# A change to a kernel

A Trainium2 kernel in Tile for eight cores. Each change is traced through the code before it is run; then its result is given, and at the end why.

## The inputs

From the reference program:

~~~python
kernel_name = 'mk_perceiver_d1_seqx_r2_2c8477'
~~~

The reference program's inputs, by name, type and shape, before any split over the cores:

~~~text
x: bfloat16 [1, 512, 512]
ctx_1024: bfloat16 [1, 8192, 512]
L0_xattn_w_sim: bfloat16 [1536]
L0_xattn_b_sim: bfloat16 [1]
L0_xattn_W_qv: bfloat16 [2048, 512]
L0_xattn_b_qv: bfloat16 [512]
L0_attn_Wq: bfloat16 [512, 1024]
L0_attn_bq: bfloat16 [1024]
L0_attn_Wk: bfloat16 [512, 256]
L0_attn_bk: bfloat16 [256]
L0_attn_Wv: bfloat16 [512, 256]
L0_attn_bv: bfloat16 [256]
L0_attn_Wo: bfloat16 [1024, 512]
L0_attn_bo: bfloat16 [512]
L0_ffn_gate_w: bfloat16 [512, 8]
L0_ffn_sh_gate: bfloat16 [512, 1024]
L0_ffn_sh_up: bfloat16 [512, 1024]
L0_ffn_sh_down: bfloat16 [1024, 512]
L0_ffn_rt_gate: bfloat16 [8, 512, 1024]
L0_ffn_rt_up: bfloat16 [8, 512, 1024]
L0_ffn_rt_down: bfloat16 [8, 1024, 512]
~~~

## The kernel

This version passes the check below. Parts that the changes do not touch are left out, as marked.

~~~python
import numpy as np
import concourse.bass as bass
from concourse import mybir
from contextlib import ExitStack
AX = ("core_a", "core_b", "hbm")
GROUPS = [list(range(8))]
BF = mybir.dt.bfloat16
F32 = mybir.dt.float32
I32 = mybir.dt.int32
ACTF = mybir.ActivationFunctionType
ALU = mybir.AluOpType
AXX = mybir.AxisListType.X
CAP = 128
WARM0 = 8
def input_shard_spec():
    return {
        "ctx_1024": (None, AX, None),
        "L0_ffn_rt_gate": (AX, None, None),
        "L0_ffn_rt_up": (AX, None, None),
        "L0_ffn_rt_down": (AX, None, None),
    }
def _consts():
    p = np.arange(128)
    ident = np.eye(128, dtype=np.float32)
# ... lines 25 to 52 left out
def kernel(tc, ins, outs):
# ... lines 54 to 67 left out
    mm = nc.tensor.matmul
    V, A, G = nc.vector, nc.scalar, nc.gpsimd
    st = ExitStack()
    ET = mybir.EngineType
    with st, tc.manual_schedule(engines={ET.PE, ET.Activation, ET.DVE, ET.SP}):
        sb = st.enter_context(tc.sbuf_pool(name="sb", bufs=1))
# ... lines 74 to 79 left out
        def S(name):
            return ps_s.tile([128, 512], F32, name=name, tag="s")
        def T(name, dt=BF):
            return ps_t.tile([128, 1024 if dt == BF else 512], dt, name=name, tag="t")
        def O(name):
            return ps_o.tile([128, 512], F32, name=name, tag="o")
        dma = nc.sync.dma_start
        xt = [p1.tile([128, 512], BF, name=f"xt{c}") for c in range(4)]
        ct = [p1.tile([128, 2, 512], BF, name=f"ct{j}") for j in range(4)]
        cv = ctx.rearrange("(p j) d -> p j d", j=8)
        identt = sb.tile([128, 128], BF, name="identt")
        w12 = sb.tile([12, 128], BF, name="w12")
# ... lines 92 to 100 left out
        wqv = p1.tile([128, 17, 512], BF, name="wqv")
        wv_v = ins["L0_xattn_W_qv"][:, :].rearrange("(c p) n -> p c n", p=128)
        G.memset(wqv[:, 16, :], 0.0)
        xo = sb.tile([64, 512], BF, name="xo")
        w1b = p1.tile([128, 512], BF, name="w1b")
        cf = sb.tile([128, 144], F32, name="cf")
        cbf = sb.tile([128, 528], BF, name="cbf")
# ... lines 108 to 117 left out
        wkk = sb.tile([128, 5, 256], BF, name="wkk")
        wvv = sb.tile([128, 5, 256], BF, name="wvv")
        wq = sb.tile([128, 5, 1024], BF, name="wq")
        wkr = sb.tile([128, 5, 256], BF, name="wkr")
        wqp = sb.tile([128, 5, 1024], BF, name="wqp")
# ... lines 123 to 126 left out
        rope = sb.tile([128, 257], F32, name="rope")
        dma(out=rope[:], in_=c_rope[bass.ds(pid, 1), :, :].rearrange("a p f -> (a p) f"))
        ropv = rope[:, 0:256].rearrange("p (k s t) -> p k s t", k=2, s=2)
        eid = rope[:, 256:257]
        mrow = sb.tile([128, 128], BF, name="mrow")
        dma(out=mrow[:], in_=c_mask[bass.ds(pid, 1), :, :].rearrange("a p f -> (a p) f"))
        gwb = sb.tile([128, 4, 8], BF, name="gwb")
# ... lines 134 to 137 left out
        wo = sb.tile([128, 9, 512], BF, name="wo")
        G.memset(wo[:, 8, :], 0.0)
        shg = sb.tile([128, 4, 1024], BF, name="shg")
        shu = sb.tile([128, 4, 1024], BF, name="shu")
        shd = sb.tile([128, 8, 512], BF, name="shd")
        rtg = sb.tile([128, 4, 1024], BF, name="rtg")
        rtu = sb.tile([128, 4, 1024], BF, name="rtu")
        rtd = sb.tile([128, 8, 512], BF, name="rtd")
        def load_o():
            wo_v = ins["L0_attn_Wo"][:, :].rearrange("(b h g d) n -> h d b g n", b=2, h=2, g=4)
            for hh in range(2):
                for b in range(2):
                    dma(out=wo[64 * hh : 64 * hh + 64, 4 * b : 4 * b + 4, :], in_=wo_v[hh, :, b])
            dma(out=wo[0:1, 8, :], in_=ins["L0_attn_bo"][None, :])
        def load_m(t_, src):
            dma(out=t_[:], in_=src.rearrange("(c p) n -> p c n", p=128))
        ident = identt[:]
# ... lines 155 to 162 left out
        ones = sb.tile([128, 128], BF, name="ones")
        V.memset(ones[:], 1.0)
        wrm = sb.tile([128, 512], BF, name="wrm")
        V.memset(wrm[:], 0.0)
        def warm(n):
            w_ = S("warm")
            for _ in range(n):
                mm(w_[:, 0:512], lhsT=wrm[:, 0:128], rhs=wrm[:], start=True, stop=True)
        warm(WARM0)
        onesd = sb.tile([128, 128], BF, name="onesd")
        V.memset(onesd[:], 1.0 / 512.0)
        onesf = sb.tile([128, 128], F32, name="onesf")
        V.memset(onesf[:], 1.0)
        epst = sb.tile([128, 1], F32, name="epst")
        V.memset(epst[:], 1e-5)
        wf = sb.tile([128, 3, 4], F32, name="wf")
        w2f, w3f = wf[:, 1, :], wf[:, 2, :]
        gwf = sb.tile([128, 4, 8], F32, name="gwf")
        G.tensor_copy(gwf[:], gwb[:])
        e64 = sb.tile([128, 4, 64], BF, name="e64")
        G.memset(e64[:], 0.0)
        for c in range(4):
            G.tensor_copy(e64[:, c, 16 * c : 16 * c + 16], e16)
        def rstd(out, var, P):
            A.activation(out, var, ACTF.Ln, bias=epst[0:P, :])
            A.activation(out, out, ACTF.Exp, scale=-0.5)
        def ln_stat(src, P, name):
            b6 = wk.tile([P, 6], F32, name=name + "_b6", tag="b6")
            mv = sb.tile([P, 2], F32, name=name + "_mv")
            rs = sb.tile([P, 1], F32, name=name + "_rs")
            V.bn_stats(b6[:], src)
            V.bn_aggr(mv[:], b6[:])
            return mv, rs
        def ln_rs(st_, P=128):
            rstd(st_[1][:], st_[0][:, 1:2], P)
        def ln_norm(dst, src, st_):
            V.tensor_scalar(dst, src, st_[0][:, 0:1], st_[1][:, 0:1], op0=ALU.subtract, op1=ALU.mult)
        hc = [p1.tile([128, 512], BF, name=f"hc{c}") for c in range(4)]
        gT = [p1.tile([128, 4, 256], BF, name=f"gT{h}") for h in range(2)]
        cT = [p1.tile([128, 4, 512], BF, name=f"cT{h}") for h in range(2)]
        def ctx_transpose(j2, pool, engs):
            dst = cT[j2 // 2][:, :, (j2 % 2) * 256 : (j2 % 2) * 256 + 256]
            for q_ in range(2):
                t = pool[0].tile([128, 1024], BF, name="ctp", tag=pool[1])
                for d_ in range(2):
                    for jj in range(2):
                        nc.tensor.transpose(t[:, (d_ * 2 + jj) * 128 : (d_ * 2 + jj + 1) * 128], ct[j2][:, jj, (2 * q_ + d_) * 128 : (2 * q_ + d_) * 128 + 128], ident)
                engs[q_](dst[:, 2 * q_ : 2 * q_ + 2], t[:, 0:512].rearrange("p (d k) -> p d k", d=2))
        def hc_transpose(h):
            for q_ in range(2):
                t = (ps_o if h else ps_s).tile([128, 1024], BF, name="htp", tag="o" if h else "s")
# ... lines 214 to 223 left out
        nmh = sb.tile([128, 4, 2], F32, name="nmh")
        negm = sb.tile([128, 4], F32, name="negm")
        lsum = sb.tile([128, 4], F32, name="lsum")
        lsh = sb.tile([128, 4, 2], F32, name="lsh")
        sts, pts, pTs = {}, {}, {}
        def smax(c, h):
            V.tensor_reduce(nmh[:, c, h : h + 1], sts[c, h][:], axis=AXX, op=ALU.max, negate=True)
        def smm(c, h, red=True):
            s = sts[c, h] = O("s") if c == 2 else S("s")
            for dc in range(4):
                mm(s[:], lhsT=gT[c // 2][:, dc, (c % 2) * 128 : (c % 2) * 128 + 128], rhs=cT[h][:, dc, :], start=(dc == 0), stop=(dc == 3))
            if red:
                smax(c, h)
        def sexp(c):
            V.tensor_tensor(negm[:, c : c + 1], nmh[:, c, 0:1], nmh[:, c, 1:2], op=ALU.min)
            pts[c] = [wk.tile([128, 512], BF, name=f"pt{h}", tag=f"pt{h}") for h in range(2)]
            for h in range(2):
                A.activation(pts[c][h][:], sts[c, h][:], ACTF.Exp, bias=negm[:, c : c + 1], accum_out=lsh[:, c, h : h + 1])
        def ptrans(c):
            pTs[c] = []
            for h, eng in ((0, V.tensor_copy), (1, A.copy)):
                tp = T("ptp")
                for j in range(4):
                    nc.tensor.transpose(tp[:, j * 128 : j * 128 + 128], pts[c][h][:, j * 128 : j * 128 + 128], ident)
                pT = wk.tile([128, 4, 128], BF, name=f"pT{h}", tag=f"pT{h}", bufs=3)
                eng(pT[:].rearrange("p a b -> p (a b)"), tp[:, 0:512])
                pTs[c].append(pT)
        def pv(c, sl=slice(0, 512)):
            o = O("o")
            for j in range(8):
                mm(o[:, 0 : sl.stop - sl.start], lhsT=pTs[c][j // 4][:, j % 4, :], rhs=ct[j // 2][:, j % 2, sl], start=(j == 0), stop=(j == 7))
            return o
        a1 = sb.tile([128, 4], F32, name="a1")
        def a1_dot(c):
            junk = wk.tile([128, 512], BF, name="junk", tag="junk")
            V.scalar_tensor_tensor(junk[:], hc[c][:], 1.0, w1b[:], op0=ALU.mult, op1=ALU.mult, accum_out=a1[:, c : c + 1])
        wqb = sb.tile([128, 8], BF, name="wqb")
        wob = sb.tile([128, 9], BF, name="wob")
        wqs = sb.tile([128, 8], F32, name="wqs")
        wos = sb.tile([128, 9], F32, name="wos")
        def fold_rows(w, n, name, after=None):
            f = p1.tile([128, n, 128], F32, name=name)
            if after is not None:
                G.tensor_copy(f[:, 0, 0:1], after)
            for j in range(0, n, 4):
                e = min(j + 4, n)
                G.tensor_tensor(f[:, j:e], w[:, j:e, 0:128], w[:, j:e, 128:256], op=ALU.add)
                for d in (256, 384):
                    G.tensor_tensor(f[:, j:e], f[:, j:e], w[:, j:e, d : d + 128], op=ALU.add)
            for d in (64, 32):
                G.tensor_tensor(f[:, :, 0:d], f[:, :, 0:d], f[:, :, d : 2 * d], op=ALU.add)
            return f
        def row_sum(k):
            junk = wk.tile([128, 512], BF, name="junka", tag="junka")
            A.activation(junk[:], wo[:, k, :], ACTF.Copy, accum_out=wos[:, k : k + 1])
        def reorder_q(b, h, eng):
            eng(
                wqp[:, :, b * 512 : b * 512 + 512].rearrange("p k (g h d) -> p k h g d", g=4, h=2)[:, :, h],
                wq[:, :, b * 512 + h * 256 : b * 512 + h * 256 + 256].rearrange("p k (g d) -> p k g d", g=4),
            )
        fq = fold_rows(wqv[:, 4:12, :], 8, "fq")
# ... lines 285 to 322 left out
        msend = sb.tile([128, 4], F32, name="msend")
        V.tensor_scalar_mul(msend[:], negm[:], -1.0)
        mall = sb.tile([128, 8, 4], F32, name="mall")
# ... lines 326 to 328 left out
        V.tensor_copy(wo[0:1, 0, 0:1], mall[0:1, 0, 0:1])
        mg = sb.tile([128, 4], F32, name="mg")
        V.tensor_reduce(mg[:], mall[:].rearrange("p r c -> p c r"), axis=AXX, op=ALU.max)
        wgt = sb.tile([128, 4], F32, name="wgt")
# ... lines 333 to 339 left out
        osA = p1.tile([128, 3, 516], BF, name="osA")
        osB = p1.tile([128, 1, 516], BF, name="osB")
        V.tensor_tensor(lsum[:], lsh[:, :, 0], lsh[:, :, 1], op=ALU.add)
        lw = sb.tile([128, 4], F32, name="lw")
        V.tensor_tensor(lw[:], lsum[:], wgt[:], op=ALU.mult)
        V.tensor_scalar_mul(osA[:, 0, 0:512], o0[:], wgt[:, 0:1])
        for os_, sl in ((osA, slice(0, 3)), (osB, slice(3, 4))):
# ... lines 347 to 350 left out
        a1_dot(0)
        o1 = pv(1)
        ptrans(3)
        a1_dot(1)
        a1_dot(2)
        a1_dot(3)
        M = sb.tile([128, 4], F32, name="M")
        V.tensor_tensor(M[:], mg[:], a1[:], op=ALU.add)
        mx1 = sb.tile([128, 1], F32, name="mx1")
        V.tensor_reduce(mx1[:], M[:], axis=AXX, op=ALU.max)
        ln_rs(so, 64)
        V.tensor_reduce(wqs[:], fq[:, :, 0:32], axis=AXX, op=ALU.add)
        V.tensor_scalar_mul(wqb[:], wqs[:], 1.0 / 512.0)
        A.activation(osA[:, 1, 0:512], o1[:], ACTF.Copy, scale=wgt[:, 1:2])
        o2 = pv(2)
        V.tensor_scalar_mul(osA[:, 2, 0:512], o2[:], wgt[:, 2:3])
        tm = T("mxT", F32)
        nc.tensor.transpose(tm[0:1, 0:128], mx1[:], identf)
        o3a = pv(3, slice(0, 256))
        o3b = pv(3, slice(256, 512))
        mxp = sb.tile([128, 1], F32, name="mxp")
        G.memset(mxp[:], 0.0)
        V.tensor_reduce(mxp[0:1, :], tm[0:1, 0:128], axis=AXX, op=ALU.max)
        hco = sb.tile([64, 512], BF, name="hco")
# ... lines 375 to 377 left out
        fT = sb.tile([128, 17, 64], BF, name="fT")
        G.memset(fT[:, 16, :], 1.0)
        tT = T("hcoT")
        for dc in range(4):
# ... lines 382 to 385 left out
        nmx = sb.tile([128, 1], F32, name="nmx")
        V.tensor_scalar_mul(nmx[:], t[:, 0:1], -1.0)
        eb = sb.tile([128, 4], BF, name="eb")
        A.activation(eb[:], M[:], ACTF.Exp, bias=nmx[:, 0:1])
        mps = O("mps")
        x1ps = O("x1ps")
        def mean1(stop):
            for k in range(4, 12):
                mm(mps[:, 0:64], lhsT=wqb[:, k - 4 : k - 3].to_broadcast([128, 128]), rhs=fT[:, k, :], start=False, stop=(stop and k == 11), skip_group_check=True)
# ... lines 395 to 398 left out
        def x1_part(ks, last=False):
            for k in ks:
                for n in range(4):
                    mm(x1ps[:, n * 64 : n * 64 + 64], lhsT=wqv[:, k, n * 128 : n * 128 + 128], rhs=fT[:, k, :], start=False, stop=(last and k == 11), skip_group_check=True)
        reorder_q(0, 0, A.copy)
        reorder_q(0, 1, A.copy)
        orA = p1.tile([128, 3, 516], BF, name="orA")
        orB = p1.tile([128, 1, 516], BF, name="orB")
        with tc.collective(replica_groups=GROUPS, shared_outs=[orA[:], orB[:]], sems=2) as cc:
            SZ = {"S": 8, "R": 8, "q": 16}
            incA = cc.remote_dma_broadcast_einops(orA[:], osA[:], remote_sem=cc.sems[0], rearrange="R (S q) c f -> S (R q) c f", sizes=SZ)
            incB = cc.remote_dma_broadcast_einops(orB[:], osB[:], remote_sem=cc.sems[1], rearrange="R (S q) c f -> S (R q) c f", sizes=SZ)
            cc.wait_inc(cc.sems[0], incA, acquire=[orA[:]])
            cc.wait_inc(cc.sems[1], incB, acquire=[orB[:]])
        x1_part([16, 0, 1])
        t = T("hb", F32)
        for dc in range(4):
            for c in range(4):
                mm(t[:, dc : dc + 1], lhsT=hc[c][:, dc * 128 : dc * 128 + 128], rhs=eb[:, c : c + 1], start=(c == 0), stop=(c == 3))
        for c in range(4):
            mm(t[:, 4:5], lhsT=ones[:], rhs=eb[:, c : c + 1], start=(c == 0), stop=(c == 3))
        re = sb.tile([128, 1], F32, name="re")
        V.reciprocal(re[:], t[:, 4:5])
        hcbar = sb.tile([128, 4], F32, name="hcbar")
        V.tensor_scalar_mul(hcbar[:], t[:, 0:4], re[:, 0:1])
        G.tensor_tensor(fT[:, 12:16, :], fT[:, 0:4, :], hcbar[:].unsqueeze(2).to_broadcast([128, 4, 64]), op=ALU.mult)
        hqp = [T("hq", F32), S("hq3")]
        rl = sb.tile([128, 64], F32, name="rl")
        def hq_mm(cs):
            for c in cs:
                or_ = orB[:, 0] if c == 3 else orA[:, c]
                hq = hqp[c // 3]
                for u_ in range(2):
                    mm(hq[:, 256 + 16 * c : 272 + 16 * c], lhsT=or_[:, 512 + u_ : 513 + u_].to_broadcast([128, 128]), rhs=e16, start=(u_ == 0), stop=(u_ == 1))
                for dc in range(4):
                    mm(hq[:, dc * 64 + c * 16 : dc * 64 + c * 16 + 16], lhsT=or_[:, dc * 128 : dc * 128 + 128], rhs=e16, start=True, stop=True)
        def hq_norm(n_, h):
            sl = slice(48, 64) if h else slice(0, 48)
            w_ = sl.stop - sl.start
            hqv = hqp[h][:, 0:256].rearrange("p (d t) -> p d t", d=4)
            if n_ == 0:
                V.reciprocal(rl[:, sl], hqp[h][:, 256 + sl.start : 256 + sl.stop])
            elif n_ == 1:
                V.tensor_tensor(fT[:, 4:8, sl], hqv[:, :, sl], rl[:, sl].unsqueeze(1).to_broadcast([128, 4, w_]), op=ALU.mult)
            else:
                V.tensor_tensor(fT[:, 8:12, sl], fT[:, 4:8, sl], fT[:, 0:4, sl], op=ALU.mult)
        hq_mm((0, 1, 2))
        hq_mm((3,))
        for n_ in range(3):
            for h in range(2):
                hq_norm(n_, h)
        fo = fold_rows(wo[:, 0:4, :], 4, "fo", orB[:, 0, 0:1])
        x1_part([2, 3])
        x1_part([12, 13, 14, 15])
        warm(2)
        x1b = sb.tile([128, 256], BF, name="x1b")
        A.copy(x1b[:], x1ps[:, 0:256])
        for dc in range(4):
            mm(mps[:, 0:64], lhsT=onesd[:], rhs=x1b[:, dc * 64 : dc * 64 + 64], start=(dc == 0), stop=False, skip_group_check=True)
        A.copy(shg[0:1, 2, 0:1], orB[0:1, 0, 0:1])
        dma(out=shg[:, 2:4], in_=shg_v[:, 2:4])
        load_m(shu, ins["L0_ffn_sh_up"][:, :])
        row_sum(4)
        row_sum(5)
        mean_s = sb.tile([128, 64], F32, name="mean_s")
        x1_part(range(4, 8))
        x1_part(range(8, 10))
        mean1(True)
        A.copy(mean_s[:], mps[:, 0:64])
        row_sum(6)
        x1_part(range(10, 12), True)
        def rs_cols(d, name, nw):
            sq = sb.tile([128, 256], BF, name=name + "sq")
            V.tensor_tensor(sq[:], d[:].rearrange("p c t -> p (c t)"), d[:].rearrange("p c t -> p (c t)"), op=ALU.mult)
            t = T(name + "st", F32)
            warm(2)
            for dc in range(4):
                mm(t[:, 0:64], lhsT=onesd[:], rhs=sq[:, dc * 64 : dc * 64 + 64], start=(dc == 0), stop=(dc == 3))
            warm(nw)
            rs = sb.tile([128, 64], F32, name=name + "rs")
            rstd(rs[:], t[:, 0:64], 128)
            return rs[:].unsqueeze(1).to_broadcast([128, 4, 64])
        d1 = sb.tile([128, 4, 64], F32, name="d1")
        V.tensor_tensor(d1[:], x1ps[:, 0:256].rearrange("p (c t) -> p c t", c=4), mean_s[:].unsqueeze(1).to_broadcast([128, 4, 64]), op=ALU.subtract)
        rs1 = rs_cols(d1, "l1", 1)
        x1s = sb.tile([128, 256], F32, name="x1s")
        A.copy(x1s[:], x1ps[:, 0:256])
        row_sum(7)
        row_sum(8)
        reorder_q(1, 0, V.tensor_copy)
        reorder_q(1, 1, V.tensor_copy)
        x1T = sb.tile([128, 5, 64], BF, name="x1T")
        G.memset(x1T[:, 4, :], 1.0)
        V.tensor_tensor(x1T[:, 0:4, :], d1[:], rs1, op=ALU.mult)
        V.tensor_reduce(wos[:, 0:4], fo[:, :, 0:32], axis=AXX, op=ALU.add)
        G.tensor_scalar_mul(wob[:], wos[:], 1.0 / 512.0)
        ks = wkk[:].rearrange("p k (h two r) -> p (k h) two r", two=2, r=32)
# ... lines 496 to 498 left out
        KO = [4, 0, 1, 2, 3]
        kps = [O("kps"), T("kps1", F32)]
        qrp_ = [S("qrp0"), S("qrp1")]
        qps_ = [S("qps0"), S("qps1")]
        def k_mm(kcs):
            for r, w_ in ((0, wkk), (1, wkr)):
                for b in range(2):
                    for kc in kcs:
                        mm(kps[r][:, b * 64 : b * 64 + 64], lhsT=w_[:, kc, b * 128 : b * 128 + 128], rhs=x1T[:, kc, :], start=(kc == 4 and b == 0), stop=(kc == 3), skip_group_check=True)
        def q_mm(kcs):
            for b in range(2):
                for g in range(4):
                    for kc in kcs:
                        mm(qps_[b][:, g * 64 : g * 64 + 64], lhsT=wqp[:, kc, (b * 4 + g) * 128 : (b * 4 + g) * 128 + 128], rhs=x1T[:, kc, :], start=(kc == 4 and g == 0), stop=(kc == 3), skip_group_check=True)
        k_mm((4,))
        q_mm((4,))
        k_mm(range(4))
        ksend = sb.tile([128, 2, 64], BF, name="ksend")
        vsend = sb.tile([64, 256], BF, name="vsend")
        k1_ = sb.tile([128, 2, 64], F32, name="k1_")
        k2_ = sb.tile([128, 2, 64], F32, name="k2_")
        kv_ = [kp[:, 0:128].rearrange("p (b t) -> p b t", b=2) for kp in kps]
        V.tensor_tensor(k1_[:], kv_[0], ropv[:, 0, 0, :].unsqueeze(1).to_broadcast([128, 2, 64]), op=ALU.mult)
        V.tensor_tensor(k2_[:], kv_[1], ropv[:, 0, 1, :].unsqueeze(1).to_broadcast([128, 2, 64]), op=ALU.mult)
        V.tensor_tensor(ksend[:], k1_[:], k2_[:], op=ALU.add)
        qb = sb.tile([128, 2, 4, 2, 4, 16], BF, name="qb")
        G.memset(qb[:], 0.0)
        qs = sb.tile([128, 2, 256], BF, name="qs")
        qc = sb.tile([128, 2, 256], BF, name="qc")
        q_mm(range(4))
        vps = O("vps")
        def v_mm(ns):
            for n_ in ns:
                mm(vps[0:64, 0:256], lhsT=x1T[:, KO[n_], :], rhs=wvv[:, KO[n_], :], start=(n_ == 0), stop=(n_ == 4))
        for b in range(2):
            for dst, r in ((qc, 0), (qs, 1)):
                V.tensor_tensor(dst[:, b].rearrange("p (g t) -> p g t", g=4), qps_[b][:, 0:256].rearrange("p (g t) -> p g t", g=4), ropv[:, 1, r, :].unsqueeze(1).to_broadcast([128, 4, 64]), op=ALU.mult)
# ... lines 536 to 541 left out
        kall = sb.tile([128, 8, 128], BF, name="kall")
        vall = sb.tile([128, 4, 256], BF, name="vall")
# ... lines 544 to 548 left out
        def at_a(c):
            n = (c + 1) * 128
            for b in range(2):
                s = sat[c, b] = S("sa")
                mm(s[:, c * 128 : n], lhsT=expd, rhs=mrow[:], start=True, stop=False, skip_group_check=True)
                mm(s[:, 0:n], lhsT=qb[:, b, c].rearrange("p h g q -> p (h g q)"), rhs=kview[:, b, 0 : c + 1], start=False, stop=True, skip_group_check=True)
# ... lines 555 to 563 left out
        ot = sb.tile([128, 2, 4, 64], BF, name="ot")
# ... lines 565 to 567 left out
        la0 = [sb.tile([128, 2], F32, name=f"la0_{c}") for c in range(2)]
        def at_b(c):
            n = (c + 1) * 128
            pat[c] = [wk.tile([128, 512], BF, name=f"p_{b}", tag=f"p_{b}", bufs=3) for b in range(2)]
            nms = []
            for b in range(2):
                nm = wk.tile([128, 1], F32, name="nm", tag="nm", bufs=4)
# ... lines 575 to 581 left out
        def at_n(c):
            n = (c + 1) * 128
            V.reciprocal(la0[c][:], la0[c][:])
            for b in range(2):
                V.tensor_scalar_mul(pat[c][b][:, 0:n], pat[c][b][:, 0:n], la0[c][:, b : b + 1])
        def at_c(c):
            n = (c + 1) * 128
            PTt[c] = []
            for b in range(2):
                tp = T("ptt")
                PT = wk.tile([128, 4, 128], BF, name=f"PT{b}", tag=f"PT{b}", bufs=3)
# ... lines 593 to 599 left out
                PTt[c].append(PT)
        def at_d(c, av, la, c0, w_):
            for b in range(2):
                for hh in range(2):
                    sl = slice(64 * hh, 64 * hh + 64)
                    for dst, is_l in ((la, True), (av, False)) if la is not None else ((av, False),):
                        dv = dst[sl, 0 : 8 * w_].rearrange("p (b g c q) -> p b c g q", b=2, g=4, q=16)[:, b, c - c0]
                        for k in range(c + 1):
                            rhs = PTt[c][b][:, k, hh * 64 : hh * 64 + 64].rearrange("p (g q) -> p g q", g=4)
                            lhsT = ones[:, 0:64] if is_l else vall[:, k, (2 * b + hh) * 64 : (2 * b + hh) * 64 + 64]
                            mm(dv, lhsT=lhsT, rhs=rhs, start=(k == 0), stop=(k == c), skip_group_check=True)
        rla = sb.tile([128, 256], F32, name="rla")
# ... lines 612 to 634 left out
        warm(3)
        x2ps = S("x2ps")
# ... lines 637 to 641 left out
        g1 = sb.tile([128, 4, 64], F32, name="g1")
# ... lines 643 to 648 left out
        d2 = sb.tile([128, 4, 64], F32, name="d2")
        V.tensor_tensor(d2[:], x2ps[:, 0:256].rearrange("p (c t) -> p c t", c=4), g1[:], op=ALU.add)
        es1.close()
        p3 = st.enter_context(tc.sbuf_pool(name="p3", bufs=1, reuse_waits="tile"))
        rs2 = rs_cols(d2, "l2", 4)
        xnb = p3.tile([128, 4, 64], BF, name="xnb")
        for h_ in range(2):
            V.tensor_tensor(xnb[:, 2 * h_ : 2 * h_ + 2], d2[:, 2 * h_ : 2 * h_ + 2], rs2[:, 0:2], op=ALU.mult)
        xnf = p3.tile([128, 4, 64], F32, name="xnf")
        G.tensor_tensor(xnf[:], d2[:], rs2, op=ALU.mult)
        A.preload_act_table_set("silu_and_others")
        xrow = [p3.tile([64, 256], BF, name=f"xrow{h_}") for h_ in range(2)]
        for h_ in range(2):
            t = T("xnr")
            for dc in range(2):
                nc.tensor.transpose(t[0:64, dc * 128 : dc * 128 + 128], xnb[:, 2 * h_ + dc, :], ident)
            V.tensor_copy(xrow[h_][:], t[0:64, 0:256])
        sg, su = O("sg"), O("su")
        def shared_in(ps_, w_, i0, i1):
            for i in range(i0, i1):
                for dc in range(4):
                    mm(ps_[:, i * 64 : i * 64 + 64], lhsT=w_[:, dc, i * 128 : i * 128 + 128], rhs=xnb[:, dc, :], start=(dc == 0), stop=(dc == 3))
        lg = S("lg")
        for dc in range(4):
            mm(lg[0:64, 0:8], lhsT=xnf[:, dc, :], rhs=gwf[:, dc, :], start=(dc == 0), stop=(dc == 3))
        shared_in(sg, shg, 0, 8)
        shared_in(su, shu, 0, 4)
        x2b = p3.tile([128, 256], BF, name="x2b")
        x2s = p3.tile([128, 256], F32, name="x2s")
        x2lo = p3.tile([128, 256], BF, name="x2lo")
        x2row = p3.tile([64, 512], F32, name="x2row")
        lgs = p3.tile([64, 8], F32, name="lgs")
        V.tensor_copy(lgs[:], lg[0:64, 0:8])
        mx8 = p3.tile([64, 8], F32, name="mx8")
        V.max(mx8[:], lgs[:])
        ix8 = p3.tile([64, 8], mybir.dt.uint32, name="ix8")
        V.max_index(ix8[:], mx8[:], lgs[:])
        route = p3.tile([64, 4], BF, name="route")
        G.memset(route[:], 0.0)
        rsc = p3.tile([64, 1], F32, name="rsc")
        A.activation(rsc[:], mx8[:, 0:1], ACTF.Tanh, scale=0.5)
        V.tensor_copy(route[:, 0:1], ix8[:, 0:1])
        V.tensor_scalar(route[:, 1:2], rsc[:], 0.5, 0.5, op0=ALU.mult, op1=ALU.add)
# ... lines 692 to 694 left out
        xall = [p3.tile([128, 4, 256], BF, name=f"xall{h_}") for h_ in range(2)]
        rall = p3.tile([128, 4, 4], BF, name="rall")
# ... lines 697 to 702 left out
        def shared_down(i0, i1):
            for i in range(i0, i1):
                for h in range(2):
                    mm(fb[h][0:64, 0:256], lhsT=sact[:, i, :], rhs=shd[:, i, h * 256 : h * 256 + 256], start=(i == 0), stop=False, skip_group_check=True)
        sth = p3.tile([128, 512], F32, name="sth")
        A.activation(sth[:], sg[:], ACTF.Silu)
        xr = S("xr")
        for dc in range(4):
# ... lines 711 to 714 left out
        for h_ in range(2):
            dma(out=rtd[:, 4 * h_ : 4 * h_ + 4], in_=rtd_v[:, 4 * h_ : 4 * h_ + 4])
        A.copy(x2row[:], xr[0:64, :])
        msk = p3.tile([128, 4], BF, name="msk")
        V.tensor_scalar(msk[:], rall[:, :, 0], eid, None, op0=ALU.is_equal)
        big = p3.tile([128, 4], BF, name="big")
        V.tensor_scalar(big[:], rall[:, :, 0], eid, 4096.0, op0=ALU.not_equal, op1=ALU.mult)
        scr = p3.tile([128, 4], F32, name="scr")
# ... lines 723 to 730 left out
        cnti = p3.tile([1, 1], I32, name="cnti")
        pos = p3.tile([128, 4], F32, name="pos")
        def dispatch(k, pool, mid, before_xs, after_xs):
            sel = pool.tile([128, 4, CAP], BF, name=f"sel{k}", tag=f"sel{min(k, 1)}")
            if k:
                pk = pool.tile([128, 4], F32, name=f"pk{k}", tag=f"pk{min(k, 1)}")
# ... lines 737 to 739 left out
            sels = pool.tile([128, 4, CAP], BF, name=f"sels{k}", tag=f"sels{min(k, 1)}")
# ... lines 741 to 749 left out
            xsT = [pool.tile([128, 2, CAP], BF, name=f"xsT{k}_{h}", tag=f"xsT{min(k, 1)}_{h}") for h in range(2)]
# ... lines 751 to 753 left out
            actT = [pool.tile([128, 2, CAP], BF, name=f"actT{k}_{i}", tag=f"actT{min(k, 1)}_{i}") for i in range(4)]
            yp = [O("yp"), T("yp", F32)]
            def down(i2):
                for i in range(2):
                    I = i2 * 2 + i
                    for h in range(2):
                        mm(yp[h][0:CAP, 0:256], lhsT=actT[i2][:, i, :], rhs=rtd[:, I, h * 256 : h * 256 + 256], start=(I == 0), stop=(I == 7))
            for i2 in range(4):
                g, u = S("g"), S("u")
                for t_, w_ in ((g, rtg), (u, rtu)):
                    for i in range(2):
                        for dc in range(4):
                            I = i2 * 2 + i
                            mm(t_[:, i * CAP : i * CAP + CAP], lhsT=w_[:, dc, I * 128 : I * 128 + 128], rhs=xsT[dc // 2][:, dc % 2, :], start=(dc == 0), stop=(dc == 3))
                gv, uv = g[:, 0 : 2 * CAP], u[:, 0 : 2 * CAP]
                th = pool.tile([128, 2 * CAP], F32, name=f"th{k}_{i2}", tag=f"th{min(k, 1)}_{i2}")
# ... lines 770 to 776 left out
                if i2 == 2:
# ... lines 778 to 780 left out
                    selT = pool.tile([128, 4, 128], BF, name=f"selT{k}", tag=f"selT{min(k, 1)}")
# ... lines 782 to 784 left out
            y = pool.tile([128, 512], BF, name=f"y{k}", tag=f"y{min(k, 1)}")
# ... lines 786 to 788 left out
        sact = p3.tile([128, 8, 64], BF, name="sact")
        oh8 = p3.tile([128, 4, 8], BF, name="oh8")
        def before_xs():
            V.tensor_tensor(sact[:].rearrange("p a b -> p (a b)"), sth[:], su[:], op=ALU.mult)
        def after_xs():
            V.tensor_tensor(oh8[:], iota[:, 0:8].unsqueeze(1).to_broadcast([128, 4, 8]), rall[:, :, 0:1].to_broadcast([128, 4, 8]), op=ALU.is_equal)
            fb.extend([O("fb0"), S("fb1")])
            shared_down(0, 1)
        def nop():
            pass
        def mid():
            shared_down(1, 2)
            t = S("cnt")
            for c in range(4):
                mm(t[0:1, 0:8], lhsT=ones[:, 0:1], rhs=oh8[:, c, :], start=(c == 0), stop=(c == 3))
            V.tensor_reduce(cnti[:], t[0:1, 0:8], axis=AXX, op=ALU.max)
        selT, y = dispatch(0, p3, mid, before_xs, after_xs)
        shared_down(2, 3)
        psd = [p3.tile([128, 2, 512], BF, name=f"psd{h}") for h in range(2)]
        def unpermute(selT_, y_, add):
            for c in range(4):
                for h, eng in ((0, V.tensor_copy), (1, A.copy)):
                    sl = slice(256 * h, 256 * h + 256)
                    pp = T("pp", F32) if h else S("pp")
                    mm(pp[:, 0:256], lhsT=selT_[0:CAP, c, :], rhs=y_[0:CAP, sl], start=True, stop=True)
                    dst = psd[c // 2][:, c % 2, sl]
                    if add:
                        V.tensor_tensor(dst, dst, pp[:, 0:256], op=ALU.add)
                    else:
                        eng(dst, pp[:, 0:256])
        unpermute(selT, y, False)
        prv = [p3.tile([128, 2, 512], BF, name=f"prv{h}") for h in range(2)]
        def exchange_partials():
            with tc.collective(replica_groups=GROUPS, shared_outs=[prv[0][:], prv[1][:]], sems=2) as cc:
                SZ = {"S": 8, "R": 8, "q": 16}
                incs = [cc.remote_dma_broadcast_einops(prv[h][:], psd[h][:], remote_sem=cc.sems[h], rearrange="R (S q) c f -> S (R q) c f", sizes=SZ) for h in range(2)]
                for h in range(2):
                    cc.wait_inc(cc.sems[h], incs[h], acquire=[prv[h][:]])
        exchange_partials()
        shared_down(3, 8)
        fsend = [p3.tile([64, 256], BF, name=f"fsend{h}") for h in range(2)]
        fin = [[p3.tile([128, 2, 256], BF, name=f"fin{h}_{g}") for g in range(2)] for h in range(2)]
        base = p3.tile([64, 2, 256], F32, name="base")
        def finish(again):
# ... lines 833 to 844 left out
            PC = [(h, g) for h in range(2) for g in range(2)]
# ... lines 846 to 861 left out
~~~

## The check

Each version is built for the chip and then run in the instruction-level simulator with its race detector on. The run must end, and the outputs must be finite and agree with the reference within bounds. A version can fail by a data race, a semaphore race, a deadlock, NaN or inf, wrong values, a read of memory that it has not written, or a refusal by the build. The simulator fills memory that was never written with NaN and refuses most reads of bytes that still belong to an earlier tile. Tile gives a tile its slot at its first write; tiles of one tag take their slots in the order in which the code first writes them, while other ready work may be reordered; a deadlock over slots is found when the kernel is built.

## Change 1, to the kernel above

~~~diff
--- before.py
+++ after.py
@@ -257,9 +257,9 @@
         def a1_dot(c):
             junk = wk.tile([128, 512], BF, name="junk", tag="junk")
             V.scalar_tensor_tensor(junk[:], hc[c][:], 1.0, w1b[:], op0=ALU.mult, op1=ALU.mult, accum_out=a1[:, c : c + 1])
-        wqb = sb.tile([128, 8], BF, name="wqb")
+        wqb = sb.tile([128, 12], BF, name="wqb")
         wob = sb.tile([128, 9], BF, name="wob")
-        wqs = sb.tile([128, 8], F32, name="wqs")
+        wqs = sb.tile([128, 12], F32, name="wqs")
         wos = sb.tile([128, 9], F32, name="wos")
         def fold_rows(w, n, name, after=None):
             f = p1.tile([128, n, 128], F32, name=name)
@@ -273,9 +273,11 @@
             for d in (64, 32):
                 G.tensor_tensor(f[:, :, 0:d], f[:, :, 0:d], f[:, :, d : 2 * d], op=ALU.add)
             return f
-        def row_sum(k):
+        def row_sum(w, k, dst):
             junk = wk.tile([128, 512], BF, name="junka", tag="junka")
-            A.activation(junk[:], wo[:, k, :], ACTF.Copy, accum_out=wos[:, k : k + 1])
+            A.activation(junk[:], w[:, k, :], ACTF.Copy, accum_out=dst)
+        def wo_sum(k):
+            row_sum(wo, k, wos[:, k : k + 1])
         def reorder_q(b, h, eng):
             eng(
                 wqp[:, :, b * 512 : b * 512 + 512].rearrange("p k (g h d) -> p k h g d", g=4, h=2)[:, :, h],
@@ -326,6 +328,8 @@
         with tc.collective(replica_groups=GROUPS, shared_outs=[mall[:]], sems=1) as cc:
             inc = cc.remote_dma_broadcast_einops(mall[:], msend[:], remote_sem=cc.sems[0], repeat="R p f -> S p R f")
             cc.wait_inc(cc.sems[0], inc, acquire=[mall[:]])
+        a1_dot(0)
+        a1_dot(1)
         V.tensor_copy(wo[0:1, 0, 0:1], mall[0:1, 0, 0:1])
         mg = sb.tile([128, 4], F32, name="mg")
         V.tensor_reduce(mg[:], mall[:].rearrange("p r c -> p c r"), axis=AXX, op=ALU.max)
@@ -348,10 +352,10 @@
             G.tensor_copy(os_[:, :, 512], lw[:, sl])
             G.tensor_tensor(os_[:, :, 513], lw[:, sl], os_[:, :, 512], op=ALU.subtract)
         so = ln_stat(xo[:], 64, "lo")
-        a1_dot(0)
+        for k in (12, 13, 14):
+            row_sum(wqv, k, wqs[:, k - 4 : k - 3])
         o1 = pv(1)
         ptrans(3)
-        a1_dot(1)
         a1_dot(2)
         a1_dot(3)
         M = sb.tile([128, 4], F32, name="M")
@@ -359,14 +363,17 @@
         mx1 = sb.tile([128, 1], F32, name="mx1")
         V.tensor_reduce(mx1[:], M[:], axis=AXX, op=ALU.max)
         ln_rs(so, 64)
-        V.tensor_reduce(wqs[:], fq[:, :, 0:32], axis=AXX, op=ALU.add)
-        V.tensor_scalar_mul(wqb[:], wqs[:], 1.0 / 512.0)
+        V.tensor_reduce(wqs[:, 0:8], fq[:, :, 0:32], axis=AXX, op=ALU.add)
         A.activation(osA[:, 1, 0:512], o1[:], ACTF.Copy, scale=wgt[:, 1:2])
+        row_sum(wqv, 15, wqs[:, 11:12])
+        for k in range(3):
+            wo_sum(k)
         o2 = pv(2)
         V.tensor_scalar_mul(osA[:, 2, 0:512], o2[:], wgt[:, 2:3])
+        V.tensor_scalar_mul(wqb[:], wqs[:], 1.0 / 512.0)
+        o3a = pv(3, slice(0, 256))
         tm = T("mxT", F32)
         nc.tensor.transpose(tm[0:1, 0:128], mx1[:], identf)
-        o3a = pv(3, slice(0, 256))
         o3b = pv(3, slice(256, 512))
         mxp = sb.tile([128, 1], F32, name="mxp")
         G.memset(mxp[:], 0.0)
@@ -389,9 +396,9 @@
         A.activation(eb[:], M[:], ACTF.Exp, bias=nmx[:, 0:1])
         mps = O("mps")
         x1ps = O("x1ps")
-        def mean1(stop):
-            for k in range(4, 12):
-                mm(mps[:, 0:64], lhsT=wqb[:, k - 4 : k - 3].to_broadcast([128, 128]), rhs=fT[:, k, :], start=False, stop=(stop and k == 11), skip_group_check=True)
+        def mean1(ks, stop=False):
+            for k in ks:
+                mm(mps[:, 0:64], lhsT=wqb[:, k - 4 : k - 3].to_broadcast([128, 128]), rhs=fT[:, k, :], start=False, stop=(stop and k == ks[-1]), skip_group_check=True)
         first = True
         for n in range(4):
             mm(x1ps[:, n * 64 : n * 64 + 64], lhsT=xo[:, n * 128 : n * 128 + 128], rhs=ident[0:64, 0:64], start=first, stop=False, skip_group_check=True)
@@ -399,7 +406,10 @@
         def x1_part(ks, last=False):
             for k in ks:
                 for n in range(4):
-                    mm(x1ps[:, n * 64 : n * 64 + 64], lhsT=wqv[:, k, n * 128 : n * 128 + 128], rhs=fT[:, k, :], start=False, stop=(last and k == 11), skip_group_check=True)
+                    mm(x1ps[:, n * 64 : n * 64 + 64], lhsT=wqv[:, k, n * 128 : n * 128 + 128], rhs=fT[:, k, :], start=False, stop=(last and k == ks[-1]), skip_group_check=True)
+        x1_part([16, 0, 1, 2, 3])
+        x1b = sb.tile([128, 256], BF, name="x1b")
+        A.copy(x1b[:], x1ps[:, 0:256])
         reorder_q(0, 0, A.copy)
         reorder_q(0, 1, A.copy)
         orA = p1.tile([128, 3, 516], BF, name="orA")
@@ -410,18 +420,6 @@
             incB = cc.remote_dma_broadcast_einops(orB[:], osB[:], remote_sem=cc.sems[1], rearrange="R (S q) c f -> S (R q) c f", sizes=SZ)
             cc.wait_inc(cc.sems[0], incA, acquire=[orA[:]])
             cc.wait_inc(cc.sems[1], incB, acquire=[orB[:]])
-        x1_part([16, 0, 1])
-        t = T("hb", F32)
-        for dc in range(4):
-            for c in range(4):
-                mm(t[:, dc : dc + 1], lhsT=hc[c][:, dc * 128 : dc * 128 + 128], rhs=eb[:, c : c + 1], start=(c == 0), stop=(c == 3))
-        for c in range(4):
-            mm(t[:, 4:5], lhsT=ones[:], rhs=eb[:, c : c + 1], start=(c == 0), stop=(c == 3))
-        re = sb.tile([128, 1], F32, name="re")
-        V.reciprocal(re[:], t[:, 4:5])
-        hcbar = sb.tile([128, 4], F32, name="hcbar")
-        V.tensor_scalar_mul(hcbar[:], t[:, 0:4], re[:, 0:1])
-        G.tensor_tensor(fT[:, 12:16, :], fT[:, 0:4, :], hcbar[:].unsqueeze(2).to_broadcast([128, 4, 64]), op=ALU.mult)
         hqp = [T("hq", F32), S("hq3")]
         rl = sb.tile([128, 64], F32, name="rl")
         def hq_mm(cs):
@@ -443,55 +441,54 @@
             else:
                 V.tensor_tensor(fT[:, 8:12, sl], fT[:, 4:8, sl], fT[:, 0:4, sl], op=ALU.mult)
         hq_mm((0, 1, 2))
+        for n_ in range(3):
+            hq_norm(n_, 0)
+        t = T("hb", F32)
+        for dc in range(4):
+            for c in range(4):
+                mm(t[:, dc : dc + 1], lhsT=hc[c][:, dc * 128 : dc * 128 + 128], rhs=eb[:, c : c + 1], start=(c == 0), stop=(c == 3))
+        for c in range(4):
+            mm(t[:, 4:5], lhsT=ones[:], rhs=eb[:, c : c + 1], start=(c == 0), stop=(c == 3))
+        re = sb.tile([128, 1], F32, name="re")
+        V.reciprocal(re[:], t[:, 4:5])
+        hcbar = sb.tile([128, 4], F32, name="hcbar")
+        V.tensor_scalar_mul(hcbar[:], t[:, 0:4], re[:, 0:1])
+        G.tensor_tensor(fT[:, 12:16, :], fT[:, 0:4, :], hcbar[:].unsqueeze(2).to_broadcast([128, 4, 64]), op=ALU.mult)
         hq_mm((3,))
         for n_ in range(3):
-            for h in range(2):
-                hq_norm(n_, h)
-        fo = fold_rows(wo[:, 0:4, :], 4, "fo", orB[:, 0, 0:1])
-        x1_part([2, 3])
-        x1_part([12, 13, 14, 15])
-        warm(2)
-        x1b = sb.tile([128, 256], BF, name="x1b")
-        A.copy(x1b[:], x1ps[:, 0:256])
+            hq_norm(n_, 1)
         for dc in range(4):
             mm(mps[:, 0:64], lhsT=onesd[:], rhs=x1b[:, dc * 64 : dc * 64 + 64], start=(dc == 0), stop=False, skip_group_check=True)
+        warm(2)
+        for k in (7, 8):
+            wo_sum(k)
         A.copy(shg[0:1, 2, 0:1], orB[0:1, 0, 0:1])
         dma(out=shg[:, 2:4], in_=shg_v[:, 2:4])
         load_m(shu, ins["L0_ffn_sh_up"][:, :])
-        row_sum(4)
-        row_sum(5)
-        mean_s = sb.tile([128, 64], F32, name="mean_s")
-        x1_part(range(4, 8))
-        x1_part(range(8, 10))
-        mean1(True)
-        A.copy(mean_s[:], mps[:, 0:64])
-        row_sum(6)
-        x1_part(range(10, 12), True)
-        def rs_cols(d, name, nw):
-            sq = sb.tile([128, 256], BF, name=name + "sq")
-            V.tensor_tensor(sq[:], d[:].rearrange("p c t -> p (c t)"), d[:].rearrange("p c t -> p (c t)"), op=ALU.mult)
-            t = T(name + "st", F32)
-            warm(2)
-            for dc in range(4):
-                mm(t[:, 0:64], lhsT=onesd[:], rhs=sq[:, dc * 64 : dc * 64 + 64], start=(dc == 0), stop=(dc == 3))
-            warm(nw)
-            rs = sb.tile([128, 64], F32, name=name + "rs")
-            rstd(rs[:], t[:, 0:64], 128)
-            return rs[:].unsqueeze(1).to_broadcast([128, 4, 64])
-        d1 = sb.tile([128, 4, 64], F32, name="d1")
-        V.tensor_tensor(d1[:], x1ps[:, 0:256].rearrange("p (c t) -> p c t", c=4), mean_s[:].unsqueeze(1).to_broadcast([128, 4, 64]), op=ALU.subtract)
-        rs1 = rs_cols(d1, "l1", 1)
-        x1s = sb.tile([128, 256], F32, name="x1s")
-        A.copy(x1s[:], x1ps[:, 0:256])
-        row_sum(7)
-        row_sum(8)
         reorder_q(1, 0, V.tensor_copy)
         reorder_q(1, 1, V.tensor_copy)
+        x1_part(range(4, 8))
+        mean1(range(4, 8))
+        x1_part(range(8, 10))
+        mean1(range(8, 16), True)
+        wo_sum(3)
+        mean_s = sb.tile([128, 64], F32, name="mean_s")
+        A.copy(mean_s[:], mps[:, 0:64])
+        x1_part(range(10, 16), True)
+        d1b = sb.tile([128, 4, 64], BF, name="d1b")
+        d1 = sb.tile([128, 4, 64], F32, name="d1")
+        for dst in (d1b, d1):
+            V.tensor_tensor(dst[:], x1ps[:, 0:256].rearrange("p (c t) -> p c t", c=4), mean_s[:].unsqueeze(1).to_broadcast([128, 4, 64]), op=ALU.subtract)
+            if dst is d1b:
+                sq1 = sb.tile([128, 4, 64], BF, name="sq1")
+                V.tensor_tensor(sq1[:], d1b[:], d1b[:], op=ALU.mult)
+        warm(2)
+        st1 = T("l1st", F32)
+        x1s = sb.tile([128, 256], F32, name="x1s")
         x1T = sb.tile([128, 5, 64], BF, name="x1T")
         G.memset(x1T[:, 4, :], 1.0)
-        V.tensor_tensor(x1T[:, 0:4, :], d1[:], rs1, op=ALU.mult)
-        V.tensor_reduce(wos[:, 0:4], fo[:, :, 0:32], axis=AXX, op=ALU.add)
-        G.tensor_scalar_mul(wob[:], wos[:], 1.0 / 512.0)
+        stdb = sb.tile([128, 64], BF, name="stdb")
+        rs1 = sb.tile([128, 64], F32, name="rs1")
         ks = wkk[:].rearrange("p k (h two r) -> p (k h) two r", two=2, r=32)
         kd = wkr[:].rearrange("p k (h two r) -> p (k h) two r", two=2, r=32)
         G.tensor_scalar_mul(kd[:, :, 0, :], ks[:, :, 1, :], -1.0)
@@ -500,39 +497,57 @@
         kps = [O("kps"), T("kps1", F32)]
         qrp_ = [S("qrp0"), S("qrp1")]
         qps_ = [S("qps0"), S("qps1")]
-        def k_mm(kcs):
-            for r, w_ in ((0, wkk), (1, wkr)):
-                for b in range(2):
-                    for kc in kcs:
-                        mm(kps[r][:, b * 64 : b * 64 + 64], lhsT=w_[:, kc, b * 128 : b * 128 + 128], rhs=x1T[:, kc, :], start=(kc == 4 and b == 0), stop=(kc == 3), skip_group_check=True)
-        def q_mm(kcs):
+        def xin(kc):
+            return d1b[:, kc, :] if kc < 4 else stdb[:]
+        def k_mm(r, kcs):
+            w_ = (wkk, wkr)[r]
             for b in range(2):
-                for g in range(4):
-                    for kc in kcs:
-                        mm(qps_[b][:, g * 64 : g * 64 + 64], lhsT=wqp[:, kc, (b * 4 + g) * 128 : (b * 4 + g) * 128 + 128], rhs=x1T[:, kc, :], start=(kc == 4 and g == 0), stop=(kc == 3), skip_group_check=True)
-        k_mm((4,))
-        q_mm((4,))
-        k_mm(range(4))
+                for kc in kcs:
+                    mm(kps[r][:, b * 64 : b * 64 + 64], lhsT=w_[:, kc, b * 128 : b * 128 + 128], rhs=xin(kc), start=(kc == 0 and b == 0), stop=(kc == 4), skip_group_check=True)
+        def q_mm(b, kcs):
+            for g in range(4):
+                for kc in kcs:
+                    mm(qps_[b][:, g * 64 : g * 64 + 64], lhsT=wqp[:, kc, (b * 4 + g) * 128 : (b * 4 + g) * 128 + 128], rhs=xin(kc), start=(kc == 0 and g == 0), stop=(kc == 4), skip_group_check=True)
+        k_mm(0, range(4))
+        for dc in range(4):
+            mm(st1[:, 0:64], lhsT=onesd[:], rhs=sq1[:, dc, :], start=(dc == 0), stop=(dc == 3))
+        A.activation(rs1[:], st1[:, 0:64], ACTF.Ln, bias=epst[:])
+        A.activation(stdb[:], rs1[:], ACTF.Exp, scale=0.5)
+        A.activation(rs1[:], rs1[:], ACTF.Exp, scale=-0.5)
+        k_mm(1, range(4))
+        q_mm(0, range(4))
+        k_mm(0, (4,))
+        k_mm(1, (4,))
+        q_mm(0, (4,))
+        q_mm(1, range(5))
+        rr = sb.tile([128, 2, 2, 64], F32, name="rr")
+        def rope_rs(k):
+            V.tensor_tensor(rr[:, k], ropv[:, k], rs1[:].unsqueeze(1).to_broadcast([128, 2, 64]), op=ALU.mult)
+        rope_rs(0)
+        G.tensor_tensor(x1T[:, 0:4, :], d1[:], rs1[:].unsqueeze(1).to_broadcast([128, 4, 64]), op=ALU.mult)
+        A.copy(x1s[:], x1ps[:, 0:256])
+        for k in range(4, 7):
+            wo_sum(k)
         ksend = sb.tile([128, 2, 64], BF, name="ksend")
         vsend = sb.tile([64, 256], BF, name="vsend")
         k1_ = sb.tile([128, 2, 64], F32, name="k1_")
         k2_ = sb.tile([128, 2, 64], F32, name="k2_")
         kv_ = [kp[:, 0:128].rearrange("p (b t) -> p b t", b=2) for kp in kps]
-        V.tensor_tensor(k1_[:], kv_[0], ropv[:, 0, 0, :].unsqueeze(1).to_broadcast([128, 2, 64]), op=ALU.mult)
-        V.tensor_tensor(k2_[:], kv_[1], ropv[:, 0, 1, :].unsqueeze(1).to_broadcast([128, 2, 64]), op=ALU.mult)
+        V.tensor_tensor(k1_[:], kv_[0], rr[:, 0, 0, :].unsqueeze(1).to_broadcast([128, 2, 64]), op=ALU.mult)
+        V.tensor_tensor(k2_[:], kv_[1], rr[:, 0, 1, :].unsqueeze(1).to_broadcast([128, 2, 64]), op=ALU.mult)
+        rope_rs(1)
         V.tensor_tensor(ksend[:], k1_[:], k2_[:], op=ALU.add)
         qb = sb.tile([128, 2, 4, 2, 4, 16], BF, name="qb")
         G.memset(qb[:], 0.0)
         qs = sb.tile([128, 2, 256], BF, name="qs")
         qc = sb.tile([128, 2, 256], BF, name="qc")
-        q_mm(range(4))
         vps = O("vps")
         def v_mm(ns):
             for n_ in ns:
                 mm(vps[0:64, 0:256], lhsT=x1T[:, KO[n_], :], rhs=wvv[:, KO[n_], :], start=(n_ == 0), stop=(n_ == 4))
         for b in range(2):
             for dst, r in ((qc, 0), (qs, 1)):
-                V.tensor_tensor(dst[:, b].rearrange("p (g t) -> p g t", g=4), qps_[b][:, 0:256].rearrange("p (g t) -> p g t", g=4), ropv[:, 1, r, :].unsqueeze(1).to_broadcast([128, 4, 64]), op=ALU.mult)
+                V.tensor_tensor(dst[:, b].rearrange("p (g t) -> p g t", g=4), qps_[b][:, 0:256].rearrange("p (g t) -> p g t", g=4), rr[:, 1, r, :].unsqueeze(1).to_broadcast([128, 4, 64]), op=ALU.mult)
             v_mm((3, 4) if b else (0, 1, 2))
             mm(qrp_[b][:, 0:256], lhsT=ident, rhs=qc[:, b, :], start=True, stop=False)
             mm(qrp_[b][:, 0:256], lhsT=rotm, rhs=qs[:, b, :], start=False, stop=True)
@@ -632,6 +647,7 @@
         V.tensor_tensor(ott[:, :, 32:64], avp[:, 0:256].rearrange("p (bg t) -> p bg t", t=32), rla[:].rearrange("p (bg t) -> p bg t", t=32), op=ALU.mult)
         for c, av in ((1, av1), (0, av0)):
             A.copy(ott[:, :, 16 * c : 16 * c + 16], av[:, 0:128].rearrange("p (bg t) -> p bg t", t=16))
+        G.tensor_scalar_mul(wob[:], wos[:], 1.0 / 512.0)
         warm(3)
         x2ps = S("x2ps")
         mps2 = O("mps2")
@@ -646,23 +662,36 @@
             for n in range(4):
                 mm(x2ps[:, n * 64 : n * 64 + 64], lhsT=wo[:, (k + 8) % 9, n * 128 : n * 128 + 128], rhs=rhs, start=first, stop=(k == 8), skip_group_check=True)
                 first = False
+        warm(2)
+        x2v = x2ps[:, 0:256].rearrange("p (c t) -> p c t", c=4)
+        d2b = sb.tile([128, 4, 64], BF, name="d2b")
+        for h_ in range(2):
+            sl = slice(2 * h_, 2 * h_ + 2)
+            V.tensor_tensor(d2b[:, sl], x2v[:, sl], g1[:, sl], op=ALU.add)
+        sq2 = sb.tile([128, 4, 64], BF, name="sq2")
+        V.tensor_tensor(sq2[:], d2b[:], d2b[:], op=ALU.mult)
         d2 = sb.tile([128, 4, 64], F32, name="d2")
-        V.tensor_tensor(d2[:], x2ps[:, 0:256].rearrange("p (c t) -> p c t", c=4), g1[:], op=ALU.add)
+        V.tensor_tensor(d2[:], x2v, g1[:], op=ALU.add)
         es1.close()
         p3 = st.enter_context(tc.sbuf_pool(name="p3", bufs=1, reuse_waits="tile"))
-        rs2 = rs_cols(d2, "l2", 4)
-        xnb = p3.tile([128, 4, 64], BF, name="xnb")
-        for h_ in range(2):
-            V.tensor_tensor(xnb[:, 2 * h_ : 2 * h_ + 2], d2[:, 2 * h_ : 2 * h_ + 2], rs2[:, 0:2], op=ALU.mult)
-        xnf = p3.tile([128, 4, 64], F32, name="xnf")
-        G.tensor_tensor(xnf[:], d2[:], rs2, op=ALU.mult)
-        A.preload_act_table_set("silu_and_others")
         xrow = [p3.tile([64, 256], BF, name=f"xrow{h_}") for h_ in range(2)]
         for h_ in range(2):
             t = T("xnr")
             for dc in range(2):
-                nc.tensor.transpose(t[0:64, dc * 128 : dc * 128 + 128], xnb[:, 2 * h_ + dc, :], ident)
-            V.tensor_copy(xrow[h_][:], t[0:64, 0:256])
+                nc.tensor.transpose(t[0:64, dc * 128 : dc * 128 + 128], d2b[:, 2 * h_ + dc, :], ident)
+            A.copy(xrow[h_][:], t[0:64, 0:256])
+        st2 = O("l2st")
+        for dc in range(4):
+            mm(st2[0:64, 64:65], lhsT=sq2[:, dc, :], rhs=onesd[:, 0:1], start=(dc == 0), stop=(dc == 3))
+        for dc in range(4):
+            mm(st2[:, 0:64], lhsT=onesd[:], rhs=sq2[:, dc, :], start=(dc == 0), stop=(dc == 3))
+        rsk = p3.tile([64, 1], F32, name="rsk")
+        rs2 = p3.tile([128, 64], F32, name="rs2")
+        A.activation(rsk[:], st2[0:64, 64:65], ACTF.Ln, bias=epst[0:64, :])
+        A.activation(rs2[:], st2[:, 0:64], ACTF.Ln, bias=epst[:])
+        A.activation(rsk[:], rsk[:], ACTF.Exp, scale=-0.5)
+        A.activation(rs2[:], rs2[:], ACTF.Exp, scale=-0.5)
+        xnb = p3.tile([128, 4, 64], BF, name="xnb")
         sg, su = O("sg"), O("su")
         def shared_in(ps_, w_, i0, i1):
             for i in range(i0, i1):
@@ -670,9 +699,8 @@
                     mm(ps_[:, i * 64 : i * 64 + 64], lhsT=w_[:, dc, i * 128 : i * 128 + 128], rhs=xnb[:, dc, :], start=(dc == 0), stop=(dc == 3))
         lg = S("lg")
         for dc in range(4):
-            mm(lg[0:64, 0:8], lhsT=xnf[:, dc, :], rhs=gwf[:, dc, :], start=(dc == 0), stop=(dc == 3))
-        shared_in(sg, shg, 0, 8)
-        shared_in(su, shu, 0, 4)
+            mm(lg[0:64, 0:8], lhsT=d2[:, dc, :], rhs=gwf[:, dc, :], start=(dc == 0), stop=(dc == 3))
+        warm(2)
         x2b = p3.tile([128, 256], BF, name="x2b")
         x2s = p3.tile([128, 256], F32, name="x2s")
         x2lo = p3.tile([128, 256], BF, name="x2lo")
@@ -682,13 +710,20 @@
         mx8 = p3.tile([64, 8], F32, name="mx8")
         V.max(mx8[:], lgs[:])
         ix8 = p3.tile([64, 8], mybir.dt.uint32, name="ix8")
-        V.max_index(ix8[:], mx8[:], lgs[:])
         route = p3.tile([64, 4], BF, name="route")
         G.memset(route[:], 0.0)
-        rsc = p3.tile([64, 1], F32, name="rsc")
-        A.activation(rsc[:], mx8[:, 0:1], ACTF.Tanh, scale=0.5)
+        z = p3.tile([64, 2], F32, name="z")
+        V.tensor_scalar(z[:, 0:1], mx8[:, 0:1], rsk[:, 0:1], -80.0, op0=ALU.mult, op1=ALU.max)
+        A.activation(z[:, 1:2], z[:, 0:1], ACTF.Exp, scale=-1.0)
+        A.preload_act_table_set("silu_and_others")
+        V.max_index(ix8[:], mx8[:], lgs[:])
         V.tensor_copy(route[:, 0:1], ix8[:, 0:1])
-        V.tensor_scalar(route[:, 1:2], rsc[:], 0.5, 0.5, op0=ALU.mult, op1=ALU.add)
+        V.tensor_tensor(xnb[:], d2b[:], rs2[:].unsqueeze(1).to_broadcast([128, 4, 64]), op=ALU.mult)
+        V.tensor_scalar_add(z[:, 1:2], z[:, 1:2], 1.0)
+        V.reciprocal(z[:, 1:2], z[:, 1:2])
+        shared_in(sg, shg, 0, 8)
+        shared_in(su, shu, 0, 4)
+        V.tensor_scalar(route[:, 1:2], z[:, 1:2], rsk[:, 0:1], None, op0=ALU.mult)
         V.tensor_tensor(x2s[:], x2ps[:, 0:256], x1s[:], op=ALU.add)
         A.copy(x2b[:], x2s[:])
         V.tensor_tensor(x2lo[:], x2s[:], x2b[:], op=ALU.subtract)
~~~

### Trace

1. Hunks in order.
 - `wqb`, `wqs` widen from 8 to 12 columns; `row_sum(w, k, dst)` is generic and `wo_sum(k)` wraps it (tag `junka`).
 - `a1_dot(0)` and `a1_dot(1)` move up; `row_sum(wqv, 12..15)` and `wo_sum(0..2)` are added on ScalarE; `tm` moves after `o3a`.
 - `mean1` and `x1_part` take ranges; `x1b` is copied before the collective.
 - The `hb` block moves after `hq_mm((0,1,2))`; `fo` goes.
 - `rs_cols` is replaced by `d1b`, `sq1`, `st1`, `stdb`, `rs1`, `rr`; K and Q use the raw difference; the copy to `x1s` moves later.
 - `wob` is computed before `x2ps`.
 - The second norm becomes `d2b`, `sq2`, `st2` (tag `o`), `rsk`, `rs2`; Tanh becomes Exp through `z`.

2. Column sums. `row_sum(wqv, k, wqs[:, k - 4 : k - 3])` for k=12,13,14 writes columns 8,9,10; k=15 writes 11; the reduce of `fq` writes 0:8. All 12 are written before `V.tensor_scalar_mul(wqb[:], wqs[:], 1.0 / 512.0)`. The ScalarE sums precede it in code and wait on nothing that VectorE does after it.

3. `wos` needs nine columns: 0,1,2 early, then 7,8, then 3, then 4,5,6. All come before `G.tensor_scalar_mul(wob[:], ...)`, which precedes the output projection. Is `wo` loaded before `wo_sum(0)`? `V.tensor_copy(wo[0:1, 0, 0:1], mall[...])` writes only one element; the call to `load_o()` lies in left-out lines and its place is not printed. The earlier reader `fold_rows(wo[:, 0:4, :], ...)` stood later, so this rests on that unseen line. No printed line shows the read to be early.

4. Mean of x1. `x1_part([16, 0, 1, 2, 3])` plus the `xo` matmuls fill `x1ps`, and `x1b` snapshots that. The mean takes `onesd` times `x1b`, then `mean1(range(4, 8))` and `mean1(range(8, 16), True)`: k=4 reads column 0, k=8 column 4, k=15 column 11 with stop. The final sum is {16,0..3} plus {4..7}, {8,9}, {10..15}, so every term counts once. Formerly 12..15 were inside `x1b`; now they come through `wqb`. The start on `dc == 0` precedes every `mean1`. Agrees.

5. Are `fT` rows ready? 0:4 and 16 are written before the first part. Rows 4:12 come from `hq_norm(.., 0)` on columns 0:48 and `hq_norm(.., 1)` on 48:64; 12:16 from the GpSimd product with `hcbar`. All precede `x1_part(range(4, 8))`. The `hb` reads use `eb` and `hc`, both older. On tag `t`, `hq` is now first written before `hb`; `hq` is read by VectorE's `hq_norm`, which waits on none of the `hb` matmuls, so a slot always comes back.

6. K and Q accumulation. `start=(kc == 0 and b == 0)`: in `kps[0]`, b=0,kc=0 clears the bank's bits and overwrites columns 0:64; b=1,kc=0 has no start, finds clear bits at 64:128 and overwrites; kc=1..3 add. Then `k_mm(0, (4,))` adds the bias term with stop. The Trainium skill's PSUM page gives exactly this idiom: first_mm only on the first matmul of the bank, disjoint columns afterwards. `qps_[0]`: g=0,kc=0 clears, g=3 overwrites at 192:256, kc=4 arrives in a second call. `q_mm(1, range(5))` likewise. `st1` has its own tile, so its starts clear nothing of K.

7. Algebra. Weights times `d1b` plus bias times `stdb`, where `stdb` = exp(0.5 ln(var+eps)), times `rs1` = exp(-0.5 ln(var+eps)), equals the weights on the normed input plus bias. The factor sits in `rr[:, k]` = `ropv[:, k]` times `rs1`, shape [128,2,64]. `rope_rs(0)` precedes `k1_` and `rope_rs(1)` precedes `qc`. `onesd` makes `rs1` equal on all partitions, so per-token columns broadcast rightly. `stdb` is read from `rs1` before the in-place Exp. V keeps the normed `x1T`, whose row 4 is ones. Closed.

8. Does the later copy to `x1s` lock tag `o`? At `k_mm(0, range(4))`, `x1ps` is still live, and ScalarE reaches its copy only after the Ln of `st1`, which TensorE issues after `k_mm(0)`. So `kps` must not need the bank of `x1ps`. `mps` was last read by `A.copy(mean_s[:], mps[:, 0:64])`, which precedes the `d1b` that K needs, so its slot is free: with two `o` slots they are `x1ps` and `kps`. The slot count is in left-out lines; `sg` with `su` both live points to at least two. `vps` comes next, needing `x1ps` after `A.copy(x1s...)` or `kps[0]` after `k1_`; both depend only on earlier matmuls. No cycle, provided a freed slot may serve any next tile of the tag; a strict rotation would tie `kps` to `x1ps`, and nothing printed asks for one.

9. Tag `t`: `l1st` is first written before `kps1`; `hq` and `hb` are already read. Tag `s`: `qps0`, `qps1`, then `qrp0`; `warm` tiles have no readers.

10. Second norm. `d2b` halves and `d2` read `x2ps` plus `g1`. The transposes of `d2b` go to `xnr` in bf16 and ScalarE empties them. `st2[0:64, 64:65]` finishes its group with stop on dc=3; then `st2[:, 0:64]` starts and clears bits, not data, so column 64 keeps its value. `rsk` is thus per-token on 64 partitions. `sg` and `su` then need two `o` slots: `mps2` is consumed for the mean, `st2` by two Ln reads that wait on no later PE work.

11. Routing. Logits are taken on raw `d2`; a positive per-token factor leaves the argmax unchanged. `z` = max(logit·rsk, -80); exp(80) is about 5.5e34, finite in fp32, and 1/(1+exp(-z)) is the sigmoid that 0.5·tanh(z/2)+0.5 gave. `route` column 1 carries sigmoid times `rsk` because `xrow` is now raw. If `sels` scales the gathered input, the product is the same; that line in `dispatch` is left out. A non-linear use on an unscaled row would differ, but nothing printed shows one. The Exp stands before `A.preload_act_table_set`.

12. Operands and space. New GpSimd work reads only `d1`, `rs1`, `wos`, all SBUF. VectorE's new two-input operations take at most one PSUM operand, and the statistics read by ScalarE are legal there. `sb` grows by about 2 KiB, while `fo` frees 2 KiB in `p1`; the total cannot be formed.

13. Engine neighbours. VectorE `z`, then ScalarE Exp, then VectorE `z + 1`: `max_index` and `xnb` between them wait only on `lgs`, `rs2`, `d2b`, already issued. Tile places the waits on each.

14. Weighing. The riskiest new access is `kps` taking an `o` slot while `x1ps` is live; the `mean_s` copy ahead of `d1b` closes it by freeing the `mps` bank. The unseen place of `load_o()` and the `sels` scaling leave some doubt. The forecast is that the version passes.

Verdict before the run: it passes the check (chance of passing: 77 in 100).

### Result

The version passed the check.

## Why change 1 passed

A near version read memory that it had not written, or went out of bounds:

~~~text
concourse.bass_interp.WorkerFailure: Worker process crashed during simulation: 1 (exit code 1), 2 (exit code 1), 3 (exit code 1), 4 (exit code 1), 5 (exit code 1), 6 (exit code 1), 7 (exit code 1), 8 (exit code 1)
Worker 1 raised RuntimeError: Attempt to read data for sbuf tensor xnb_1211 (id: 184) accessed memory that's potentially conflicting with
- xt1_117 (line 87, id: 7)
(The other workers' errors are in this exception's `raised`, and on stderr.)
~~~

From that version to this one:

~~~diff
--- before.py
+++ after.py
@@ -702,6 +702,4 @@
             mm(lg[0:64, 0:8], lhsT=d2[:, dc, :], rhs=gwf[:, dc, :], start=(dc == 0), stop=(dc == 3))
         warm(2)
-        shared_in(sg, shg, 0, 8)
-        shared_in(su, shu, 0, 4)
         x2b = p3.tile([128, 256], BF, name="x2b")
         x2s = p3.tile([128, 256], F32, name="x2s")
@@ -724,4 +722,6 @@
         V.tensor_scalar_add(z[:, 1:2], z[:, 1:2], 1.0)
         V.reciprocal(z[:, 1:2], z[:, 1:2])
+        shared_in(sg, shg, 0, 8)
+        shared_in(su, shu, 0, 4)
         V.tensor_scalar(route[:, 1:2], z[:, 1:2], rsk[:, 0:1], None, op0=ALU.mult)
         V.tensor_tensor(x2s[:], x2ps[:, 0:256], x1s[:], op=ALU.add)
~~~

The place most easily broken is the order of `xnb`'s first write against its readers. `xnb` is a `p3` tile, and `p3` opens after `es1.close()`, so its bytes may still belong to an earlier tile until something writes it.

In this version the write is `V.tensor_tensor(xnb[:], d2b[:], rs2[:].unsqueeze(1).to_broadcast([128, 4, 64]), op=ALU.mult)`. After it, in code order, come `shared_in(sg, shg, 0, 8)` and `shared_in(su, shu, 0, 4)`, whose matmuls take `rhs=xnb[:, dc, :]`. The write therefore gives the tile its slot, and the matmuls depend on it.

The near version had both calls right after the `lg` matmuls and `warm(2)`, ahead of the multiply. Its message names a read of `xnb_1211` whose bytes conflict with `xt1_117`, an earlier tile: the read preceded the first write. The lines that differ are only those two calls.

The rule, from the check's text and the message, is that a tile gets its slot at its first write and most reads of bytes still belonging to an earlier tile are refused, a matmul's read of `xnb` here among them. The other risk, the raw-difference K and Q sums, is kept right by `start=(kc == 0 and b == 0)` for K, `start=(kc == 0 and g == 0)` for Q, the bias input `stdb` and the factor in `rr`.

On a chip. No chip run of this version is shown, and a pass in the simulator leaves that open.

The trace in hindsight. The forecast was right, but the trace never tested the access that broke the near version. Step 13 mentions `xnb` only as a VectorE neighbour of `z`, and step 1 omits the move of `shared_in`. Step 14 names `kps` as riskiest, which no run shows failing.

Step 12 says "`sb` grows by about 2 KiB", and a recount bears that out. Per partition, the tiles `d1b`, `sq1`, `d2b`, `sq2` add 512 bytes each, `rr` 1024, `stdb` 128, `rs1` 256 and the wider sums 24. The two `rs_cols` tiles pairs, 2 × (512 + 256), go, leaving about 1.9 KiB net; the figure holds.

Step 13 says that `max_index` and `xnb` "wait only on `lgs`, `rs2`, `d2b`", but `V.max_index` also reads `mx8`; VectorE writes that just before, so the conclusion of the step stands.

Steps 3, 8 and 11 rested on left-out lines: the place of `load_o()`, the slot count, `sels`. The pass settles those doubts for the simulator.

To carry over. When a change moves a tile's first write later, check that every reader, including calls of helpers defined earlier, stands after that write in code order, above all for a tile in a pool that reuses closed space.
